# A change to a kernel

A Trainium2 kernel in raw Bass. Each change is traced through the code before it is run; then its result is given, and at the end why.

## The inputs

From the reference program:

~~~python
kernel_name = 'mk_xattn_ffn_d2_seqx_r8_7dc8a7'
~~~

The reference program's inputs, by name, type and shape:

~~~text
x: float32 [4, 256, 256]
itok_BxS_13_99985: int32 [4, 256]
ctx_2048: float32 [4, 256, 256]
itok_BxS_0_1023: int32 [4, 256]
L0_ffn_router_w: float32 [16, 256]
L0_ffn_w_gate: float32 [16, 256, 176]
L0_ffn_w_up: float32 [16, 256, 176]
L0_ffn_w_down: float32 [16, 176, 256]
L0_ffn_sh_gate: float32 [256, 704]
L0_ffn_sh_up: float32 [256, 704]
L0_ffn_sh_down: float32 [704, 256]
L0_ffn_sh_gate_w: float32 [256, 1]
L1_xattn_W_kvc: float32 [256, 64]
L1_xattn_W_dq: float32 [256, 96]
L1_xattn_W_uq: float32 [96, 2048]
L1_xattn_W_qr: float32 [96, 1024]
L1_xattn_W_uk: float32 [64, 2048]
L1_xattn_W_kr: float32 [64, 64]
L1_xattn_W_uv: float32 [64, 2048]
L1_xattn_W_o: float32 [2048, 256]
L1_ffn_w_gate: float32 [1024, 256]
L1_ffn_w_up: float32 [1024, 256]
L1_ffn_w_down: float32 [256, 1024]
~~~

## The kernel

This version passes the check below. Parts that the changes do not touch are left out, as marked.

~~~python
from contextlib import ExitStack
import numpy as np
import concourse.bass as bass
from concourse import mybir
F32 = mybir.dt.float32
F32R = mybir.dt.float32r
BF16 = mybir.dt.bfloat16
I32 = mybir.dt.int32
U32 = mybir.dt.uint32
ALU = mybir.AluOpType
ACT = mybir.ActivationFunctionType
AX_X = mybir.AxisListType.X
P = 128
BANK = 512
B, S, D = 4, 256, 256
N = B * S
NT = N // P
TB = S // P
KD = D // P
HALF = N // 2
# ... lines 21 to 29 left out
H, HD, R, KVC, QC = 16, 128, 64, 64, 96
NPAIR = H // 2
LOOKBACK = 8
NEG = -1e30
SM_SCALE = float(np.float32(1.0) / np.sqrt(np.float32(HD + R)))
FI = 1024
NF = FI // P
# ... lines 37 to 39 left out
K_ID = 0
K_ONE = K_ID + P
# ... lines 42 to 44 left out
K_HAD = K_KEY + S
K_IOTA = K_HAD + P
K_MHALF = K_IOTA + E
K_RND = K_MHALF + NT
K_END = K_RND + 2
def odd(a):
    return bin(a).count("1") % 2 == 1
def build(nc, x_d, tok_d, seg_d, ctxT_d, router_d, gu_d, dn_d, kvc_d, dq_d, uq_d, uk_d, uv_d, qr_d, qrs_d,
# ... lines 53 to 55 left out
    with ctx:
        def sb(name, shape, dt=F32, scope=ctx):
            return scope.enter_context(nc.sbuf_tensor(name, shape, dt))
        def sem(name):
            return ctx.enter_context(nc.semaphore(name))
        bank = [ctx.enter_context(nc.psum_tensor(f"bank{i}", [P, BANK], F32)) for i in range(8)]
        X = sb("X", [P, NT, D])
        const = sb("const", [P, K_END])
        ident = const[:, K_ID:K_ID + P]
        ones = const[:, K_ONE:K_ONE + P]
# ... lines 66 to 68 left out
        had1 = const[:, K_HAD:K_HAD + P]
# ... lines 70 to 73 left out
        nrnd = const[:, K_RND + 1:K_RND + 2]
# ... lines 75 to 83 left out
        hn = sb("hn", [P, 2, D])
# ... lines 85 to 91 left out
        bscale = sb("bscale", [P, 3])
        brec = sb("brec", [P, 3])
        ax, xinv, xrec = [sb(n, [P, NT]) for n in ("ax", "xinv", "xrec")]
# ... lines 95 to 104 left out
        m.update(place(4096,
                       {"wo": ([P, H, D], F32)},
                       {"bits": ([P, 3, 2048], BF16)}))
        m.update(place(2048,
                       {"ctxT": ([P, KD, N], F32)},
                       {"bias": ([P, NT, S], F32)}))
        m.update(place(2 * KD * N,
                       {"H_hi": ([P, KD, N], F32R),
                        "H_lo": ([P, KD, N], F32R)},
                       {"xr": ([P, NT, D], F32)}))
        m.update(place(10240 + 7168,
                       {"aq_hi": ([QC, NPAIR, 2 * P], F32R),
                        "aq_lo": ([QC, NPAIR, 2 * P], F32R),
                        "bq_hi": ([QC, NPAIR, P], F32R),
                        "bq_lo": ([QC, NPAIR, P], F32R),
                        "vo_hi": ([P, NPAIR, D], F32R),
                        "vo_lo": ([P, NPAIR, D], F32R),
# ... lines 122 to 125 left out
                       {"hpB_hi": ([P, NF, HALF], F32R),
                        "hpB_lo": ([P, NF, HALF], F32R)}))
        wo, bits, ctxT, bias, H_hi, H_lo, xr, K_hi, K_lo, V_hi, V_lo = [m[k] for k in (
            "wo bits ctxT bias H_hi H_lo xr K_hi K_lo V_hi V_lo").split()]
# ... lines 130 to 142 left out
            ssum = sb("ssum", [P, 2, 4], F32, late)
            srec = sb("srec", [P, 2, 4], F32, late)
            pT_hi = sb("pT_hi", [P, 2, 2, 2 * S], F32R, late)
            pT_lo = sb("pT_lo", [P, 2, 2, 2 * S], F32R, late)
            o_hi = sb("o_hi", [P, 2, S], F32R, late)
            o_lo = sb("o_lo", [P, 2, S], F32R, late)
        last = ExitStack()
# ... lines 150 to 162 stand in the diff
            fm = sb("fm", [P, NT], F32, last)
            fu = sb("fu", [P, NT], F32, last)
            fi = sb("fi", [P, NT], F32, last)
            fr = sb("fr", [P, NT], F32, last)
            fs = sb("fs", [P, NT], F32, last)
            fo = sb("fo", [P, NT], F32, last)
        gu_raw = sb("gu_raw", [P, 2, 4 * P])
        dn_raw = sb("dn_raw", [P, 2, D])
        first = ExitStack()
        with first:
# ... lines 173 to 177 left out
            qr = sb("qr", [QC, NPAIR, 2 * R], F32, first)
            qrs = sb("qrs", [QC, NPAIR, 2 * R], F32, first)
# ... lines 180 to 187 left out
            with one:
                h1n = sb("h1n", [P, 2, D], F32, one)
                hT_hi = sb("hT_hi", [P, 2, KD, P], F32R, one)
                hT_lo = sb("hT_lo", [P, 2, KD, P], F32R, one)
                asel = sb("asel", [P, 2, D], F32, one)
                asil = sb("asil", [P, 2, D], F32, one)
                gpr = sb("gpr", [P, 2, D], F32, one)
# ... lines 195 to 201 left out
        with moe:
            gu_hi = sb("gu_hi", [P, 2, 4 * P], F32R, moe)
            gu_lo = sb("gu_lo", [P, 2, 4 * P], F32R, moe)
            dn_hi = sb("dn_hi", [P, 2, D], F32R, moe)
            dn_lo = sb("dn_lo", [P, 2, D], F32R, moe)
            sgB = sb("sgB", [P, N], F32, moe)
            combB = sb("combB", [P, 2, N], F32, moe)
            gsil = sb("gsil", [P, 2, HALF], F32, moe)
            gup = sb("gup", [P, 2, HALF], F32, moe)
            hid = sb("hid", [P, 2, HALF], F32, moe)
            hid_hi = sb("hid_hi", [P, 4, HALF], F32R, moe)
            hid_lo = sb("hid_lo", [P, 4, HALF], F32R, moe)
# ... lines 214 to 243 left out
        (ht3_p, ht3_a, ht3_v, qc_p, qc_a, qc_v, ab_p, rot_v, qm_v, qa_g, qh_a, ql_g, s_p, sm_v, nm_v, ex_a, rc_v,
         pn_g, pn_a, pt_p, ph_a, pl_v, o_p, oh_a, ol_v, y_p, x3_v) = [sem(n) for n in (
             "ht3_p ht3_a ht3_v qc_p qc_a qc_v ab_p rot_v qm_v qa_g qh_a ql_g s_p sm_v nm_v ex_a rc_v "
             "pn_g pn_a pt_p ph_a pl_v o_p oh_a ol_v y_p x3_v").split()]
        (had_a, hads_a, xa_v, xi_v, xs_v, xr_v, xt_p, xq_a, dg_v, db_p, db_a, bg_p, bu_p, bt_v, bs_a, bh_v, bhh_a,
         bhl_g, f_p, f1_a, ff_v, fm_v, fsc_v, fr_a, fc_v, ft_p, ft_a, fo_p, x4_v, outd) = [sem(n) for n in (
             "had_a hads_a xa_v xi_v xs_v xr_v xt_p xq_a dg_v db_p db_a bg_p bu_p bt_v bs_a bh_v bhh_a "
             "bhl_g f_p f1_a ff_v fm_v fsc_v fr_a fc_v ft_p ft_a fo_p x4_v outd").split()]
        block = ctx.enter_context(nc.Block())
        PREP = ([("kvT", n) for n in range(2)] + [("K", eo, n, ab) for eo in range(2) for n in range(2) for ab in range(2)]
                + [("V",)] + [("M", n) for n in range(2)] + [("VO", n) for n in range(NPAIR // 2)])
        NPREP = len(PREP)
        VT = 8
        UNITS = 2 * NCH
# ... lines 258 to 265 stand in the diff
            eng.matmul(out, w_hi, m_hi, start=first, stop=False, **kw)
            eng.matmul(out, w_hi, m_lo, start=False, stop=False, **kw)
            return eng.matmul(out, w_lo, m_hi, start=False, stop=last, **kw)
        @block.sync
        def _(sp):
            for i in range(2):
                sp.dma_start(X[:, 4 * i:4 * i + 4, :], x_d[:, 4 * i:4 * i + 4, :]).then_inc(xin[i], 16)
# ... lines 273 to 327 left out
            for t in range(NT):
                sp.wait_ge(x4_v, t + 1)
                sp.dma_start(out_d[t * P:(t + 1) * P, :], X[:, t, :]).then_inc(outd, 16)
            sp.wait_ge(outd, 16 * NT)
        @block.gpsimd
        def _(pool):
# ... lines 334 to 364 left out
            def share01(i):
# ... lines 366 to 369 left out
                pool.tensor_tensor(pr[:, r, 0:2, :], pr[:, r, 0:2, :],
                                   srec[:, r, 0:2].unsqueeze(2).to_broadcast([P, 2, S]), ALU.mult).then_inc(pn_g, 1)
            def q_add(i):
                r = i % 2
                pool.wait_ge(rot_v, i + 1)
                pool.wait_ge(qm_v, i + 1)
# ... lines 376 to 399 left out
            for v in range(2 * NF):
                pool.wait_ge(bhh_a, v + 1)
                n, c = divmod(v, NF)
                pool.tensor_tensor(hp_lo[n][:, c, :], hp[:, v % 2, :], hp_hi[n][:, c, :].bitcast(F32), ALU.subtract
                                   ).then_inc(bhl_g, 1)
        @block.scalar
        def _(act):
# ... lines 407 to 409 left out
            def copy(out, in_):
                return act.activation(out, in_, ACT.Copy)
            for k in range(KD):
                act.wait_ge(ctxin[k], 16)
                copy(ctx_hi[:, k, :], ctxT[:, k, :]).then_inc(cx_a, 1)
            act.wait_ge(tin, 48)
            copy(rw_hi[:, :, :], rw[:, :, :]).then_inc(rw_a, 1)
# ... lines 417 to 433 left out
            def hi_h(t, tp, ta, bk):
                act.wait_ge(tp, t + 1)
                copy(H_hi[:, :, t * P:(t + 1) * P],
                     bk[:, 0:D].rearrange("p (k q) -> p k q", k=KD)).then_inc(ta, 1)
# ... lines 438 to 449 left out
            copy(dq_hi[:, :, :], dq[:, :, :]).then_inc(wsp_a, 1)
            act.wait_ge(wq_in[2], 32)
            copy(aq_hi[:, :, R:3 * R], qr[:, :, :])
            copy(bq_hi[:, :, :], qrs[:, :, :]).then_inc(wsp_a, 1)
            for u, unit in enumerate(PREP):
                b = prep_bank(u)
                if unit[0] == "K":
                    _, eo, n, ab = unit
                    if ab:
                        act.wait_ge(kk_v, 2 * eo + n + 1)
                        copy(K_hi[:, eo, n * HALF:(n + 1) * HALF], kA[:, n, :]).then_inc(kh_a, 1)
                    continue
                act.wait_ge(pps_p, u + 1)
                if unit[0] == "kvT":
                    copy(kvT_hi[:, unit[1] * HALF:(unit[1] + 1) * HALF], b[0:KVC, :]).then_inc(pevac_a, 1)
                if unit[0] == "V":
                    act.wait_ge(vz_v, 1)
                    copy(V_hi[:, :, KVC:2 * KVC], b[:, :].rearrange("p (t c) -> p t c", t=NT)).then_inc(pevac_a, 1)
                if unit[0] == "M":
# ... lines 469 to 471 left out
                    copy(aq_hi[:, js, 3 * R:4 * R], src[:, :, 1, :]).then_inc(pevac_a, 1)
                if unit[0] == "VO":
                    copy(vo_hi[:, 2 * unit[1]:2 * unit[1] + 2, :], b[:, :].rearrange("p (j d) -> p j d", j=2)
                         ).then_inc(pevac_a, 1)
            def hi_gu(c):
# ... lines 477 to 479 left out
                copy(gu_hi[:, c % 2, :], gu_raw[:, c % 2, :]).then_inc(gh_a, 1)
            def hi_dn(c):
# ... lines 482 to 484 left out
                copy(dn_hi[:, c % 2, :], dn_raw[:, c % 2, :]).then_inc(dh_a, 1)
            act.wait_ge(pfree_v, NPREP)
            hi_gu(0)
            for n in range(2):
                act.wait_ge(z_p, n + 1)
                act.activation(sgB[:, n * HALF:(n + 1) * HALF], bank[4 + n][:, :], ACT.Tanh, scale=0.5
# ... lines 491 to 496 left out
            def hi_hid(v):
# ... lines 498 to 500 left out
                copy(hid_hi[:, v % 4, :], hid[:, v % 2, :]).then_inc(hh_a, 1)
            def ternary_round(i):
                act.wait_ge(bsc_v, i + 1)
                act.activation(bw[:, :], bw[:, :], ACT.Identity, bias=rnd[:, :], scale=brec[:, i:i + 1]
                               ).then_inc(bits_a, 1)
            def ternary_end(i):
                act.wait_ge(bc_v, i + 1)
                act.activation(bits[:, i, :], bw[:, :], ACT.Identity, bias=nrnd[:, :]).then_inc(bt_a, 1)
# ... lines 509 to 525 left out
            def hi_q(b_):
                act.wait_ge(qc_p, b_ + 1)
                copy(q_hi[:, b_ * S:(b_ + 1) * S], bank[3][0:QC, 0:S]).then_inc(qc_a, 1)
# ... lines 529 to 532 left out
            def hi_Q(i):
                act.wait_ge(qa_g, 2 * (i + 1))
                if i >= 2:
                    act.wait_ge(s_p, 2 * (i - 1))
                copy(Q_hi[:, i % 2, :], Q[:, i % 2, :]).then_inc(qh_a, 1)
            def exps(i):
# ... lines 539 to 541 left out
                for z in range(4):
                    e = act.activation(pr[:, i % 2, z, :], sc[:, i % 2, z, :], ACT.Exp, bias=nmax[:, i % 2, z:z + 1],
                                       scale=SM_SCALE, accum_out=ssum[:, i % 2, z:z + 1])
                    if z % 2:
                        e.then_inc(ex_a, 1)
            def share23(i):
                act.wait_ge(rc_v, 2 * i + 2)
                for z in range(2, 4):
                    e = act.activation(pr[:, i % 2, z, :], pr[:, i % 2, z, :], ACT.Copy,
                                       scale=srec[:, i % 2, z:z + 1])
                e.then_inc(pn_a, 1)
            def hi_p(i):
                for h in range(2):
                    act.wait_ge(pt_p, 2 * i + h + 1)
                    if i >= 2:
                        act.wait_ge(o_p, i - 1)
                    copy(pT_hi[:, i % 2, h, :], bank[4 + h][:, :]).then_inc(ph_a, 1)
            def hi_o(i):
                act.wait_ge(o_p, i + 1)
# ... lines 561 to 566 stand in the diff
                if 0 <= i - 1 < PAIRS:
                    hi_Q(i - 1)
                if 0 <= i - 3 < PAIRS:
                    exps(i - 3)
# ... lines 571 to 589 stand in the diff
            def hi_b(v):
                n, c = divmod(v, NF)
                act.wait_ge(bh_v, v + 1)
                copy(hp_hi[n][:, c, :], hp[:, v % 2, :]).then_inc(bhh_a, 1)
            def f_copy(t):
                act.wait_ge(f_p, 2 * (t + 1))
                if t >= 2:
                    act.wait_ge(ff_v, 2 * (t - 1))
                copy(f1[:, t % 2, :], bank[5][:, :]).then_inc(f1_a, 1)
            def f_round(t):
                act.wait_ge(fsc_v, t + 1)
                act.activation(F[:, t % 2, :], F[:, t % 2, :], ACT.Identity, bias=rnd[:, :], scale=fs[:, t:t + 1]
                               ).then_inc(fr_a, 1)
            def f_bits(t):
                for z in range(2):
                    act.wait_ge(ft_p, 2 * t + z + 1)
                    if t >= 2:
                        act.wait_ge(fo_p, t - 1)
# ... lines 608 to 625 stand in the diff
                return pe.transpose(out, in_, ident)
            def turn1(t):
                pe.wait_ge(hn_v, t + 1)
                if t >= 1:
                    pe.wait_ge(hT_v, t)
                for k in range(KD):
                    e = turn(bank[0][:, k * P:(k + 1) * P], h1n[:, t % 2, k * P:(k + 1) * P])
                e.then_inc(hT_p, 1)
            def turn2(t):
# ... lines 635 to 637 left out
                for k in range(KD):
                    e = turn(bank[1][:, k * P:(k + 1) * P], gpr[:, t % 2, k * P:(k + 1) * P])
                e.then_inc(gT_p, 1)
            def product1(t, b0, w_hi, w_lo, ready, free, done):
                pe.wait_ge(ready, t + 1)
                for z in range(2):
                    if t >= 1:
                        pe.wait_ge(free, NE0 * (t - 1) + 2 * z + 2)
                    cols = slice(z * BANK, (z + 1) * BANK)
                    for k in range(KD):
                        out = bank[b0 + z][:, :]
                        pe.matmul(out, w_hi[:, t % 2, k, :], ctx_hi[:, k, cols], start=(k == 0), stop=False)
                        pe.matmul(out, w_hi[:, t % 2, k, :], ctx_lo[:, k, cols], start=False, stop=False)
                        e = pe.matmul(out, w_lo[:, t % 2, k, :], ctx_hi[:, k, cols], start=False, stop=(k == KD - 1))
                    e.then_inc(done, 1)
            def turn3(t, ready, free, done, bk):
# ... lines 654 to 656 left out
                for k in range(KD):
                    e = turn(bk[:, k * P:(k + 1) * P], hn[:, t % 2, k * P:(k + 1) * P])
# ... lines 659 to 688 left out
            for u, unit in enumerate(PREP):
# ... lines 690 to 692 left out
                if unit[0] == "kvT":
                    cols = slice(unit[1] * HALF, (unit[1] + 1) * HALF)
                    for k in range(KD):
                        e = split3(pe, b[:, :], kvc_hi[:, k, :], kvc_lo[:, k, :], ctx_hi[:, k, cols],
                                   ctx_lo[:, k, cols], k == 0, k == KD - 1)
                elif unit[0] == "K":
                    _, eo, n, ab = unit
                    pe.wait_ge(kvT_v, n + 1)
                    cols = slice(n * HALF, (n + 1) * HALF)
                    e = split3(pe, b[:, :], kr_hi[:, 2 * eo + ab, :], kr_lo[:, 2 * eo + ab, :], kvT_hi[:, cols],
                               kvT_lo[:, cols], True, True)
                elif unit[0] == "V":
# ... lines 705 to 709 left out
                elif unit[0] == "M":
# ... lines 711 to 721 left out
            def shared_gate(n):
                for k in range(KD):
                    cols = slice(n * HALF, (n + 1) * HALF)
# ... lines 725 to 727 left out
            def gate_up(v):
                c, n = divmod(v, 2)
                pe.wait_ge(gl_g, c + 1)
                cols = slice(n * HALF, (n + 1) * HALF)
# ... lines 732 to 772 left out
            for t in range(NT):
# ... lines 774 to 777 left out
                if t % 2:
                    b_ = t // 2
                    pe.wait_ge(ht3_v, t + 1)
                    if b_ >= 1:
                        pe.wait_ge(qc_v, b_)
                    cols = slice(b_ * S, (b_ + 1) * S)
                    for k in range(KD):
                        e = split3(pe, bank[3][0:QC, 0:S], dq_hi[:, k, :], dq_lo[:, k, :],
                                   H_hi[:, k, cols], H_lo[:, k, cols], k == 0, k == KD - 1)
                    e.then_inc(qc_p, 1)
            pe.wait_ge(qc_v, B)
            pe.wait_ge(x2_v, NT)
            def queries(i):
                b_, j = divmod(i, NPAIR)
                cols = slice(b_ * S, (b_ + 1) * S)
                if i >= 1:
                    pe.wait_ge(qm_v, i)
                for h in range(2):
                    w = slice(h * P, (h + 1) * P)
                    split3(pe, bank[0][:, h * S:(h + 1) * S], aq_hi[:, j, w], aq_lo[:, j, w], q_hi[:, cols],
                           q_lo[:, cols], True, True)
                if i >= 1:
                    pe.wait_ge(rot_v, i)
                split3(pe, bank[1][:, 0:S], bq_hi[:, j, :], bq_lo[:, j, :], q_hi[:, cols], q_lo[:, cols], True, True
                       ).then_inc(ab_p, 1)
            def scores(i):
                b_, r = i // NPAIR, i % 2
                pe.wait_ge(ql_g, i + 1)
                for h in range(2):
                    if i >= 1:
                        pe.wait_ge(sm_v, 4 * (i - 1) + 2 * h + 2)
                    for u in range(TB):
                        w = slice(h * S + u * P, h * S + (u + 1) * P)
                        cols = slice(b_ * S, (b_ + 1) * S)
                        e = split3(pe, bank[2 + h][:, u * S:(u + 1) * S], Q_hi[:, r, w], Q_lo[:, r, w],
                                   K_hi[:, h, cols], K_lo[:, h, cols], True, True)
                    e.then_inc(s_p, 1)
            def turn_p(i):
                for h in range(2):
# ... lines 817 to 819 left out
                    for kc in range(TB):
                        for u in range(TB):
                            e = turn(bank[4 + h][:, kc * S + u * P:kc * S + (u + 1) * P],
                                     pr[:, i % 2, 2 * h + u, kc * P:(kc + 1) * P])
                    e.then_inc(pt_p, 1)
            def values(i):
                b_, r = i // NPAIR, i % 2
                if i >= 1:
                    pe.wait_ge(ol_v, i)
                for h in range(2):
                    pe.wait_ge(pl_v, 2 * i + h + 1)
                    c0 = 0 if h else KVC
                    for kc in range(TB):
                        w = (slice(None), TB * b_ + kc, slice(c0, c0 + P))
                        cols = slice(kc * S, (kc + 1) * S)
                        e = split3(pe, bank[6][:, 0:S], V_hi[w], V_lo[w], pT_hi[:, r, h, cols],
                                   pT_lo[:, r, h, cols], h == 0 and kc == 0, h == 1 and kc == TB - 1)
                e.then_inc(o_p, 1)
            def outputs(i):
                (b_, j), r = divmod(i, NPAIR), i % 2
                pe.wait_ge(ol_v, i + 1)
                if j == 0 and b_ >= 1:
                    pe.wait_ge(x3_v, TB * b_)
                for u in range(TB):
                    w = slice(u * P, (u + 1) * P)
                    e = split3(pe, bank[7][:, u * D:(u + 1) * D], o_hi[:, r, w], o_lo[:, r, w],
# ... lines 846 to 851 stand in the diff
                if i < PAIRS:
                    queries(i)
                if 0 <= i - 2 < PAIRS:
                    scores(i - 2)
                if 0 <= i - 4 < PAIRS:
# ... lines 857 to 884 stand in the diff
                n, x = divmod(t, NT // 2)
                tile = slice(x * P, (x + 1) * P)
                for z in range(2):
                    if t >= 1:
                        pe.wait_ge((ff_v, f1_a)[z], (2 * t, t)[z])
                    for r in range(4):
                        m_ = had[:, r, :, :].rearrange("p q j -> p (q j)")
                        pe.matmul(bank[4 + z][:, :], hp_hi[n][:, 4 * z + r, tile], m_, start=(r == 0), stop=False)
                        e = pe.matmul(bank[4 + z][:, :], hp_lo[n][:, 4 * z + r, tile], m_, start=False, stop=(r == 3))
# ... lines 894 to 925 stand in the diff
            def link(ins):
                links[0] += 1
                ins.then_inc(ch_v, 1)
                dve.wait_ge(ch_v, links[0])
            def lo(out, in_, hi):
                return dve.tensor_tensor(out, in_, hi.bitcast(F32), ALU.subtract)
            def copy(out, in_):
                return dve.tensor_copy(out, in_)
            dve.wait_ge(tin, 48)
            for e_ in range(3):
                link(dve.tensor_scalar(ge[:, e_, :], tok[:, :], float((e_ + 1) * PER_EXPERT), None, ALU.is_ge))
            dve.tensor_scalar(pick[:, 0, :], ge[:, 0, :], -1.0, 1.0, ALU.mult, ALU.add)
            dve.tensor_tensor(pick[:, 1, :], ge[:, 0, :], ge[:, 1, :], ALU.subtract)
            dve.tensor_tensor(pick[:, 2, :], ge[:, 1, :], ge[:, 2, :], ALU.subtract)
            copy(pick[:, 3, :], ge[:, 2, :])
            copy(segf[:, 0, :], seg[:, :])
            link(dve.tensor_scalar(segf[:, 1, :], seg[:, :], float(-LOOKBACK), None, ALU.add))
            def moments(l, t):
                link(dve.bn_stats(stats[:, t, :], X[:, t, :]))
                link(dve.bn_aggr(mv[:, l, t, :], stats[:, t, :]))
            def normal(out, l, t):
                return dve.tensor_scalar(out, X[:, t, :], mv[:, l, t, 0:1], rstd[:, l, t:t + 1], ALU.subtract,
                                         ALU.mult)
# ... lines 949 to 960 left out
            def lo1(t):
                dve.wait_ge(hT_a, t + 1)
                lo(hT_lo[:, t % 2, :, :], bank[0][:, 0:D].rearrange("p (k q) -> p k q", k=KD),
                   hT_hi[:, t % 2, :, :]).then_inc(hT_v, 1)
            def select(t, out, b0, made, done, first_in):
                for e_ in range(NE0):
                    dve.wait_ge(made, 2 * t + e_ // 2 + 1)
                    src = bank[b0 + e_ // 2][:, (e_ % 2) * D:(e_ % 2 + 1) * D]
                    if e_ == 0 and first_in is None:
                        ins = dve.tensor_scalar(out, src, pick[:, 0, t:t + 1], None, ALU.mult)
                    else:
                        ins = dve.scalar_tensor_tensor(out=out, in0=src, scalar=pick[:, e_, t:t + 1], in1=out,
                                                       op0=ALU.mult, op1=ALU.add)
# ... lines 974 to 977 left out
            def gprod(t):
# ... lines 979 to 981 left out
                dve.tensor_tensor(gpr[:, t % 2, :], asil[:, t % 2, :], asel[:, t % 2, :], ALU.mult
                                  ).then_inc(gpr_v, 1)
            def lo2(t):
                dve.wait_ge(gT_a, t + 1)
                lo(gT_lo[:, t % 2, :, :], bank[1][:, 0:D].rearrange("p (k q) -> p k q", k=KD),
                   gT_hi[:, t % 2, :, :]).then_inc(gT_v, 1)
            def x1(t):
                select(t, X[:, t, :], 4, mm2_p, x1_v, X)
# ... lines 990 to 996 left out
            def lo_h(t, ta, tv, bk):
                dve.wait_ge(ta, t + 1)
                tile = slice(t * P, (t + 1) * P)
                lo(H_lo[:, :, tile], bk[:, 0:D].rearrange("p (k q) -> p k q", k=KD),
# ... lines 1001 to 1030 left out
            for u, unit in enumerate(PREP):
                b = prep_bank(u)
                if unit[0] == "K":
# ... lines 1034 to 1042 left out
                    dve.tensor_tensor(dst[:, n, :].rearrange("p (b s) -> p b s", b=2),
                                      b[:, :].rearrange("p (b s) -> p b s", b=2),
                                      table.unsqueeze(1).to_broadcast([P, 2, S]), ALU.mult).then_inc(pfree_v, 1)
                    if ab:
# ... lines 1047 to 1050 left out
                        cols = slice(n * HALF, (n + 1) * HALF)
# ... lines 1052 to 1055 left out
                if unit[0] == "kvT":
                    cols = slice(unit[1] * HALF, (unit[1] + 1) * HALF)
# ... lines 1058 to 1073 left out
            copy(logit[:, :, :], bank[7][:, 0:NT * E].rearrange("p (t e) -> p t e", t=NT)).then_inc(lg_v, 1)
# ... lines 1075 to 1078 left out
            def routing():
# ... lines 1080 to 1098 left out
                dve.tensor_tensor(comb[:, :, :], comb[:, :, :], rsum[:, :].unsqueeze(2).to_broadcast([P, NT, E]),
                                  ALU.mult).then_inc(cmb_v, 1)
            def hidden(v):
# ... lines 1102 to 1106 left out
                if v < 2:
                    dve.wait_ge(sg_a, v + 1)
                    half = sgB[:, v * HALF:(v + 1) * HALF]
                    dve.tensor_scalar(half, half, 0.5, 0.5, ALU.mult, ALU.add).then_inc(sg_v, 1)
# ... lines 1111 to 1127 left out
            def see(t):
                link(dve.tensor_scalar(bias[:, t, :], keyix, segf[:, 0, t:t + 1], NEG, ALU.is_gt, ALU.mult))
                link(dve.tensor_scalar(sbias[:, :], keyix, segf[:, 1, t:t + 1], NEG, ALU.is_lt, ALU.mult))
                dve.tensor_tensor(bias[:, t, :], bias[:, t, :], sbias[:, :], ALU.add).then_inc(bias_v, 1)
                dve.wait_ge(bias_v, t + 1)
            for v in range(UNITS + 1):
                if v == 4:
                    routing()
                if v == VT:
                    for z in range(2):
                        dve.wait_ge(cbt_p, 1)
                        copy(combT[:, z * BANK:(z + 1) * BANK], bank[2 * (v % 2) + z][0:E, :]).then_inc(cbt_v, 1)
# ... lines 1140 to 1148 left out
                if v in (13, 21, 29):
                    i = (v - 13) // 8
                    dve.wait_ge(btot_g, i + 1)
                    link(dve.tensor_scalar(bscale[:, i:i + 1], btot[:, i:i + 1], 1.0 / (FI * D), EPS, ALU.mult,
                                           ALU.max))
                    dve.reciprocal(brec[:, i:i + 1], bscale[:, i:i + 1]).then_inc(bsc_v, 1)
# ... lines 1155 to 1160 left out
            def x2(t):
                dve.wait_ge(down_p, UNITS - 1 + t // (NT // 2))
                link(dve.tensor_tensor(X[:, t, :], X[:, t, :], bank[4 + t // 2][:, (t % 2) * D:(t % 2 + 1) * D],
# ... lines 1164 to 1171 left out
            def lo_q(b_):
                dve.wait_ge(qc_a, b_ + 1)
                cols = slice(b_ * S, (b_ + 1) * S)
                lo(q_lo[:, cols], bank[3][0:QC, 0:S], q_hi[:, cols]).then_inc(qc_v, 1)
# ... lines 1176 to 1186 left out
            def rotate(i):
# ... lines 1188 to 1191 left out
                dve.tensor_tensor(rot[:, r, :], bank[1][:, 0:S], sin1, ALU.mult).then_inc(rot_v, 1)
                dve.tensor_tensor(Q[:, r, :], bank[0][:, :], cos2, ALU.mult).then_inc(qm_v, 1)
            def masked(i, h):
                b_, r = i // NPAIR, i % 2
                if i >= 2:
                    dve.wait_ge(ex_a, 2 * (i - 2) + h + 1)
                dve.wait_ge(s_p, 2 * i + h + 1)
                for u in range(TB):
                    z = 2 * h + u
                    dve.tensor_tensor_reduce(sc[:, r, z, :], bank[2 + h][:, u * S:(u + 1) * S],
                                             bias[:, TB * b_ + u, :], 1.0, -3.0e38, ALU.add, ALU.max,
                                             smax[:, r, z:z + 1]).then_inc(sm_v, 1)
                if h:
                    dve.wait_ge(sm_v, 4 * (i + 1))
                    dve.tensor_scalar(nmax[:, r, :], smax[:, r, :], -SM_SCALE, None, ALU.mult).then_inc(nm_v, 1)
# ... lines 1207 to 1216 left out
            def x3(b_):
                dve.wait_ge(y_p, NPAIR * (b_ + 1))
                for u in range(TB):
                    t = TB * b_ + u
                    dve.tensor_tensor(X[:, t, :], X[:, t, :], bank[7][:, u * D:(u + 1) * D], ALU.add
                                      ).then_inc(x3_v, 1)
            def moments4(t):
                dve.wait_ge(x3_v, t + 1)
                moments(3, t)
                dve.tensor_scalar(vare[:, 3, t:t + 1], mv[:, 3, t, 1:2], EPS, None, ALU.add).then_inc(ln_v, 1)
            def quantise(t):
                dve.wait_ge(ln_p, 1 + 2 * NT + t + 1)
                link(normal(hn[:, t % 2, :], 3, t))
                link(dve.tensor_reduce(ax[:, t:t + 1], hn[:, t % 2, :], AX_X, ALU.max, apply_absolute_value=True))
                link(dve.tensor_scalar(xinv[:, t:t + 1], ax[:, t:t + 1], EPS, 1.0 / QB, ALU.max, ALU.mult))
                link(dve.reciprocal(xrec[:, t:t + 1], xinv[:, t:t + 1]))
# ... lines 1233 to 1239 stand in the diff
                    rotate(i)
                if 0 <= i - 3 < PAIRS:
                    inverse(i - 3, 0)
                    inverse(i - 3, 1)
                if 0 <= i - 2 < PAIRS:
                    masked(i - 2, 0)
                    masked(i - 2, 1)
                if 0 <= i - 4 < PAIRS:
                    lo_o(i - 4)
                if i >= X3_LAG:
# ... lines 1250 to 1279 stand in the diff
                dve.wait_ge(f1_a, t + 1)
                if t >= 2:
                    dve.wait_ge(ft_p, 2 * (t - 1))
# ... lines 1283 to 1288 stand in the diff
                link(dve.tensor_scalar(fi[:, t:t + 1], fm[:, t:t + 1], 1.0 / QB, None, ALU.mult))
                link(dve.reciprocal(fr[:, t:t + 1], fi[:, t:t + 1]))
                dve.tensor_tensor(fs[:, t:t + 1], fr[:, t:t + 1], fu[:, t:t + 1], ALU.mult).then_inc(fsc_v, 1)
            def clip(t):
                dve.wait_ge(fr_a, t + 1)
                dve.tensor_scalar(F[:, t % 2, :], F[:, t % 2, :], ROUND - QB, ROUND + QB - 1.0, ALU.max, ALU.min
                                  ).then_inc(fc_v, 1)
# ... lines 1296 to 1315 stand in the diff
    k[:, K_ONE:K_ONE + P] = 1.0
    half = R // 2
    inv = (np.float32(1.0) / np.float32(10000.0) ** (np.arange(half, dtype=np.float32) / np.float32(half)))
    ang = np.arange(S, dtype=np.float32)[:, None] * inv.astype(np.float32)
    cos, sin = np.cos(ang).T.astype(np.float32), np.sin(ang).T.astype(np.float32)
    cos, sin = np.concatenate([cos, cos]), np.concatenate([-sin, sin])
    k[0:R, K_COS:K_COS + S] = 1.0
# ... lines 1323 to 1325 left out
    k[:, K_SIN:K_SIN + S] = np.concatenate([sin, sin])
    k[:, K_KEY:K_KEY + S] = np.arange(S)
    k[:, K_HAD:K_HAD + P] = [[-1.0 if odd(a & b) else 1.0 for b in range(P)] for a in range(P)]
    k[:, K_IOTA:K_IOTA + E] = np.arange(E)
# ... lines 1330 to 1333 left out
def kernel(x, itok_BxS_13_99985, ctx_2048, itok_BxS_0_1023, L0_ffn_router_w, L0_ffn_w_gate, L0_ffn_w_up,
# ... lines 1335 to 1339 left out
    a = np.asarray
    c = np.ascontiguousarray
# ... lines 1342 to 1346 left out
    def columns(w, shared):
        w, shared = a(w), a(shared)
        pad = np.zeros((D, C_SH * P - I_SH), shared.dtype)
        flat = np.concatenate([shared, pad, w.transpose(1, 0, 2).reshape(D, E * I_MOE)], axis=1)
        return flat.reshape(KD, P, NCH, P).transpose(2, 1, 0, 3)
    gu = np.stack([columns(L0_ffn_w_gate, L0_ffn_sh_gate), columns(L0_ffn_w_up, L0_ffn_sh_up)], axis=2)
    down = a(L0_ffn_sh_down)
    dn = np.concatenate([down, np.zeros((C_SH * P - I_SH, D), down.dtype), a(L0_ffn_w_down).reshape(E * I_MOE, D)])
# ... lines 1355 to 1357 left out
    wo = a(L1_xattn_W_o).reshape(H, HD, D).transpose(1, 0, 2)
    qr = a(L1_xattn_W_qr).reshape(QC, NPAIR, 2, R)
    half = R // 2
    qrs = np.concatenate([qr[..., half:], qr[..., :half]], axis=-1)[:, :, ::-1, :]
    krw = a(L1_xattn_W_kr)
    krs = np.concatenate([krw[:, half:], krw[:, :half]], axis=-1)
    eye, zero = np.eye(KVC, dtype=krw.dtype), np.zeros((KVC, R), krw.dtype)
    kr = np.stack([np.concatenate(z, axis=1) for z in ((eye, krw), (zero, krs), (krw, eye), (krs, zero))], axis=1)
    kvc = np.concatenate([rows(L1_xattn_W_kvc), np.zeros((P, KD, P - KVC), np.float32)], axis=2)
    router = np.concatenate([a(L0_ffn_router_w).T, np.tile(a(L0_ffn_sh_gate_w), (1, P))], axis=1)
    bits = np.stack([rows(a(L1_ffn_w_gate).T).reshape(P, 2048), rows(a(L1_ffn_w_up).T).reshape(P, 2048),
                     rows(a(L1_ffn_w_down).T).reshape(P, 2048)])
    arrays = {
        "x": a(x).reshape(NT, P, D).transpose(1, 0, 2), "tok": by_token(itok_BxS_13_99985),
        "seg": by_token(itok_BxS_0_1023), "ctxT": rows(a(ctx_2048).reshape(N, D).T),
        "router": rows(router), "gate_up": gu.reshape(NCH, P, 4 * P), "down": dn.reshape(NCH, P, D),
        "kvc": kvc, "dq": rows(L1_xattn_W_dq), "uq": uq, "uk": uk, "uv": uv, "qr": qr.reshape(QC, NPAIR, 2 * R),
        "qrs": qrs.reshape(QC, NPAIR, 2 * R), "kr": kr, "wo": wo, "bits": bits, "consts": constants(),
# ... lines 1376 to 1380 left out
    out = nc.dram_tensor("out_dram", (N, D), F32, kind="ExternalOutput").ap()
    build(nc, *args, out)
    r = run_bass_kernel_spmd(nc, [arrays], core_ids=[0])
    return r.results[0]["out_dram"].reshape(B, S, D)
~~~

## The check

Each version is built for the chip and then run in the instruction-level simulator with its race detector on. The run must end, and the outputs must be finite and agree with the reference within bounds. A version can fail by a data race, a semaphore race, a deadlock, NaN or inf, wrong values, a read of memory that it has not written, or a refusal by the build. The simulator fills memory that was never written with NaN and refuses most reads of bytes that still belong to an earlier tile. The race detector takes semaphore waits and drains, with what follows from them, as order. Queue order serves between TensorE's matmuls and transposes, except in the row-tile case below; on another engine it does not order a compute instruction's write after an earlier compute instruction's read, whatever the distance. It also counts as data races, when nothing orders them, two engines on one PSUM bank and 32-partition quadrant, reads included; two matmuls from different row tiles of one tiling mode into one bank and quadrant; and two Pool instructions in which different Q7 cores both read or both write the same 16 partitions, the cores being counted from each operand's start partition. A wait on an engine's compute instruction covers its earlier compute instructions. Most reads of SBUF or PSUM bytes last written under another tensor's name are refused, padding included.

## Change 1, to the kernel above

~~~diff
--- before.py
+++ after.py
@@ -150,13 +150,13 @@
         with last:
             xqT = sb("xqT", [P, KD, N], BF16, last)
             invB = sb("invB", [P, N], F32, last)
+            diag = sb("diag", [P, 2, P], F32, last)
+            had = sb("had", [P, 4, 4, P], F32R, last)
             gt = sb("gt", [P, 2, BANK], F32, last)
-            diag = gt[:, :, 0:P]
             gsl = sb("gsl", [P, 2, BANK], F32, last)
             hp = sb("hp", [P, 2, BANK], F32, last)
             hp_hi = [sb("hpA_hi", [P, NF, HALF], F32R, last), m["hpB_hi"]]
             hp_lo = [sb("hpA_lo", [P, NF, HALF], F32R, last), m["hpB_lo"]]
-            had = sb("had", [P, 4, 4, P], F32R, last)
             f1 = sb("f1", [P, 2, BANK], F32, last)
             F = sb("F", [P, 2, FI], F32, last)
             fqT = sb("fqT", [P, 2, NF, P], BF16, last)
@@ -258,8 +258,20 @@
         PAIRS = B * NPAIR
         X3_LAG = NPAIR - 1 + 6
         SLOTS = X3_LAG + (B - 1) * NPAIR + 2
-        TRANS = [NF + 1 + 2 * t for t in range(NT // 2)] + [2 * NF + 1 + t for t in range(NT // 2)]
-        LAST_SLOTS = TRANS[-1] + 4
+        TURN_SLOT = {PAIRS + 1 + t // 2: (t - t % 2, t - t % 2 + 1) for t in range(NT - TB)}
+        HAD_SLOT = PAIRS + 3
+        LATE_TURN = 3
+        AHEAD = NF + 2
+        def units_after(t):
+            return [v for v in range(AHEAD + 2 * t, AHEAD + 2 * t + 2) if v < 2 * NF]
+        def unit_bank(v, g):
+            return 2 * (v % 3 if v < NF else v % 2) + g
+        def last_in_bank(v):
+            return max((w for w in range(v) if unit_bank(w, 0) == unit_bank(v, 0)), default=None)
+        def x_bank(t):
+            return t % 2 if t < NT - TB else 6 + t % 2
+        def final_bank(t):
+            return 6 if t < TB else t % 2
         def prep_bank(u):
             return bank[2 + u % 4]
         def split3(eng, out, w_hi, w_lo, m_hi, m_lo, first, last, **kw):
@@ -561,6 +573,18 @@
                 if i >= 2:
                     act.wait_ge(y_p, i - 1)
                 copy(o_hi[:, i % 2, :], bank[6][:, 0:S]).then_inc(oh_a, 1)
+            def signs():
+                act.wait_ge(s_p, 2 * PAIRS)
+                for r in range(4):
+                    for q in range(4):
+                        e = act.activation(had[:, r, q, :], had1, ACT.Copy, scale=-1.0 if odd(r & q) else 1.0)
+                e.then_inc(had_a, 1)
+            def bits_x(t):
+                bk = bank[x_bank(t)]
+                act.wait_ge(xt_p, t + 1)
+                act.activation(xqT[:, :, t * P:(t + 1) * P], bk[:, 0:D].rearrange("p (k q) -> p k q", k=KD),
+                               ACT.Identity, bias=nrnd[:, :]).then_inc(xq_a, 1)
+                copy(invB[:, t * P:(t + 1) * P], bk[:, D:D + P]).then_inc(xq_a, 1)
             for i in range(SLOTS):
                 if 0 <= i - 4 < PAIRS:
                     hi_p(i - 4)
@@ -571,19 +595,10 @@
                     share23(i - 3)
                 if 0 <= i - 4 < PAIRS:
                     hi_o(i - 4)
-            act.wait_ge(x3_v, NT)
-            sign = [[odd(r & q) for q in range(4)] for r in range(4)]
-            for r in range(4):
-                for q in range(4):
-                    e = act.activation(had[:, r, q, :], had1, ACT.Copy, scale=-1.0 if sign[r][q] else 1.0)
-            e.then_inc(had_a, 1)
-            for t in range(NT):
-                act.wait_ge(xt_p, t + 1)
-                act.activation(xqT[:, :, t * P:(t + 1) * P],
-                               bank[t % 2][:, 0:D].rearrange("p (k q) -> p k q", k=KD), ACT.Identity,
-                               bias=nrnd[:, :]).then_inc(xq_a, 1)
-                act.wait_ge(db_p, t + 1)
-                copy(invB[:, t * P:(t + 1) * P], bank[2 + t % 2][:, 0:P]).then_inc(db_a, 1)
+                for t in TURN_SLOT.get(i, ()):
+                    bits_x(t)
+                if i == HAD_SLOT:
+                    signs()
             def silu_b(v):
                 act.wait_ge(bt_v, v + 1)
                 act.activation(gsl[:, v % 2, :], gt[:, v % 2, :], ACT.Silu, scale=bscale[:, 0:1]).then_inc(bs_a, 1)
@@ -608,18 +623,25 @@
                     act.activation(fqT[:, t % 2, 4 * z:4 * z + 4, :],
                                    bank[6 + z][:, :].rearrange("p (c q) -> p c q", c=4), ACT.Identity,
                                    bias=nrnd[:, :]).then_inc(ft_a, 1)
-            for z in range(LAST_SLOTS):
-                if z < 2 * NF:
-                    silu_b(z)
-                if 1 <= z <= 2 * NF:
-                    hi_b(z - 1)
-                for t in range(NT):
-                    if z == TRANS[t]:
-                        f_copy(t)
-                    if z == TRANS[t] + 1:
-                        f_round(t)
-                    if z == TRANS[t] + 2:
-                        f_bits(t)
+            silu_b(0)
+            for v in range(1, AHEAD):
+                silu_b(v)
+                hi_b(v - 1)
+                if v == LATE_TURN:
+                    for t in range(NT - TB, NT):
+                        bits_x(t)
+            hi_b(AHEAD - 1)
+            for t in range(NT + 1):
+                if t < NT:
+                    f_copy(t)
+                if t >= 1:
+                    f_bits(t - 1)
+                if t < NT:
+                    f_round(t)
+                for v in units_after(t):
+                    silu_b(v)
+                for v in units_after(t):
+                    hi_b(v)
         @block.tensor
         def _(pe):
             def turn(out, in_):
@@ -846,6 +868,18 @@
                                vo_hi[:, j, :], vo_lo[:, j, :], j == 0 and u == 0, j == NPAIR - 1,
                                skip_group_check=True)
                 e.then_inc(y_p, 1)
+            def turn_x(t):
+                bk = bank[x_bank(t)]
+                pe.wait_ge(xr_v, t + 1)
+                pe.wait_ge(dg_v, t + 1)
+                if t < TB:
+                    pe.wait_ge(qm_v, PAIRS)
+                    pe.wait_ge(rot_v, PAIRS)
+                elif t < NT - TB:
+                    pe.wait_ge(xq_a, 2 * (t - 1))
+                for k in range(KD):
+                    turn(bk[:, k * P:(k + 1) * P], xr[:, t, k * P:(k + 1) * P])
+                pe.matmul(bk[:, D:D + P], ones, diag[:, t % 2, :], start=True, stop=True).then_inc(xt_p, 1)
             for i in range(SLOTS):
                 if 0 <= i - 4 < PAIRS:
                     turn_p(i - 4)
@@ -857,28 +891,19 @@
                     values(i - 4)
                 if 0 <= i - 5 < PAIRS:
                     outputs(i - 5)
-            for t in range(NT):
-                pe.wait_ge(xr_v, t + 1)
-                if t >= 2:
-                    pe.wait_ge(xq_a, t - 1)
-                for k in range(KD):
-                    e = turn(bank[t % 2][:, k * P:(k + 1) * P], xr[:, t, k * P:(k + 1) * P])
-                e.then_inc(xt_p, 1)
-                pe.wait_ge(dg_v, t + 1)
-                if t >= 2:
-                    pe.wait_ge(db_a, t - 1)
-                pe.matmul(bank[2 + t % 2][:, 0:P], ones, diag[:, t % 2, :], start=True, stop=True).then_inc(db_p, 1)
-            pe.wait_ge(xq_a, NT)
-            pe.wait_ge(db_a, NT)
+                for t in TURN_SLOT.get(i, ()):
+                    turn_x(t)
             def products(v):
                 n, c = divmod(v, NF)
                 cols = slice(n * HALF, (n + 1) * HALF)
+                before = last_in_bank(v)
+                pe.wait_ge(xq_a, 2 * NT if n else 2 * (NT - TB))
                 for g in range(2):
-                    if v >= 2:
-                        pe.wait_ge((bt_v, bh_v)[g], v - 1)
+                    if before is not None:
+                        pe.wait_ge((bt_v, bh_v)[g], before + 1)
                     for k in range(KD):
                         w = slice(k * FI + c * P, k * FI + (c + 1) * P)
-                        e = pe.matmul(bank[2 * (v % 2) + g][:, :], bits[:, g, w], xqT[:, k, cols], start=(k == 0),
+                        e = pe.matmul(bank[unit_bank(v, g)][:, :], bits[:, g, w], xqT[:, k, cols], start=(k == 0),
                                       stop=(k == KD - 1))
                     e.then_inc((bg_p, bu_p)[g], 1)
             def transform(t):
@@ -894,32 +919,44 @@
                     e.then_inc(f_p, 1)
             def turn_f(t):
                 pe.wait_ge(fc_v, t + 1)
+                if 1 <= t <= TB:
+                    pe.wait_ge(x4_v, t)
                 for z in range(2):
                     if t >= 1:
-                        pe.wait_ge((x4_v, ft_a)[z], (t, 2 * t)[z])
+                        pe.wait_ge(ft_a, 2 * t + z - 1)
                     for c in range(4):
                         e = turn(bank[6 + z][:, c * P:(c + 1) * P], F[:, t % 2, (4 * z + c) * P:(4 * z + c + 1) * P])
                     e.then_inc(ft_p, 1)
             def final(t):
                 pe.wait_ge(ft_a, 2 * (t + 1))
+                if TB <= t < 2 * TB:
+                    pe.wait_ge(bt_v, 2 * NF)
+                    pe.wait_ge(bh_v, 2 * NF)
+                elif t >= 2 * TB:
+                    pe.wait_ge(x4_v, t - 1)
                 for c in range(NF):
-                    e = pe.matmul(bank[6][:, 0:D], fqT[:, t % 2, c, :], bits[:, 2, c * D:(c + 1) * D],
+                    e = pe.matmul(bank[final_bank(t)][:, 0:D], fqT[:, t % 2, c, :], bits[:, 2, c * D:(c + 1) * D],
                                   start=(c == 0), stop=(c == NF - 1))
                 e.then_inc(fo_p, 1)
+            for v in range(AHEAD):
+                if v == LATE_TURN:
+                    for t in range(NT - TB, NT):
+                        turn_x(t)
+                products(v)
             pe.wait_ge(had_a, 1)
-            for z in range(LAST_SLOTS):
-                if z < 2 * NF:
-                    products(z)
-                for t in range(NT):
-                    if z == TRANS[t] + 2:
-                        final(t)
-                for t in range(NT):
-                    if z == TRANS[t]:
-                        pe.wait_ge(bhl_g, NF * (t // (NT // 2) + 1))
-                        transform(t)
-                for t in range(NT):
-                    if z == TRANS[t] + 1:
-                        turn_f(t)
+            pe.wait_ge(xq_a, 2 * NT)
+            for t in range(NT + 2):
+                if t < NT:
+                    pe.wait_ge(bhl_g, NF * (t // (NT // 2) + 1))
+                    transform(t)
+                if t >= 2:
+                    final(t - 2)
+                for v in units_after(t)[:1]:
+                    products(v)
+                if 1 <= t <= NT:
+                    turn_f(t - 1)
+                for v in units_after(t)[1:]:
+                    products(v)
         @block.vector
         def _(dve):
             links = [0]
@@ -1233,7 +1270,11 @@
                 link(dve.tensor_scalar(xr[:, t, :], hn[:, t % 2, :], xrec[:, t:t + 1], ROUND, ALU.mult, ALU.add))
                 dve.tensor_scalar(xr[:, t, :], xr[:, t, :], ROUND - QB, ROUND + QB - 1.0, ALU.max, ALU.min
                                   ).then_inc(xr_v, 1)
-            for i in range(SLOTS + 2):
+            def diagonal(t):
+                if t >= 2:
+                    dve.wait_ge(xt_p, t - 1)
+                dve.tensor_scalar(diag[:, t % 2, :], ident, xinv[:, t:t + 1], None, ALU.mult).then_inc(dg_v, 1)
+            for i in range(X3_LAG + NPAIR * (B - 1) + 1):
                 if 0 <= i - 4 < PAIRS:
                     lo_p(i - 4)
                 if i < PAIRS:
@@ -1250,30 +1291,26 @@
                     b_, w = divmod(i - X3_LAG, NPAIR)
                     if w == 0:
                         x3(b_)
-                    if w in (0, 1):
+                    if w in (0, 1) and b_ < B - 1:
                         moments4(TB * b_ + w)
                     if w in (2, 3):
                         quantise(TB * b_ + w - 2)
-            for t in range(NT):
-                if t >= 2:
-                    dve.wait_ge(db_p, t - 1)
-                dve.tensor_scalar(diag[:, t % 2, :], ident, xinv[:, t:t + 1], None, ALU.mult).then_inc(dg_v, 1)
-            link(dve.tensor_scalar(fu[:, :], xinv[:, :], bscale[:, 1:2], float(1.0 / np.sqrt(FI)), ALU.mult,
-                                   ALU.mult))
+                for t in TURN_SLOT.get(i, ()):
+                    diagonal(t)
             def gate_b(v):
                 n, c = divmod(v, NF)
                 dve.wait_ge(bg_p, v + 1)
-                dve.wait_ge(db_a, NT)
+                dve.wait_ge(xq_a, NT * (n + 1))
                 if v >= 2:
                     dve.wait_ge(bs_a, v - 1)
-                dve.tensor_tensor(gt[:, v % 2, :], bank[2 * (v % 2)][:, :], invB[:, n * HALF:(n + 1) * HALF],
+                dve.tensor_tensor(gt[:, v % 2, :], bank[unit_bank(v, 0)][:, :], invB[:, n * HALF:(n + 1) * HALF],
                                   ALU.mult).then_inc(bt_v, 1)
             def up_b(v):
                 dve.wait_ge(bu_p, v + 1)
                 dve.wait_ge(bs_a, v + 1)
                 if v >= 2:
                     dve.wait_ge(bhl_g, v - 1)
-                dve.tensor_tensor(hp[:, v % 2, :], gsl[:, v % 2, :], bank[2 * (v % 2) + 1][:, :], ALU.mult
+                dve.tensor_tensor(hp[:, v % 2, :], gsl[:, v % 2, :], bank[unit_bank(v, 1)][:, :], ALU.mult
                                   ).then_inc(bh_v, 1)
             def butterfly(t):
                 r = t % 2
@@ -1283,6 +1320,8 @@
                 for z, op in enumerate((ALU.add, ALU.subtract)):
                     ins = dve.tensor_tensor(F[:, r, z * BANK:(z + 1) * BANK], bank[4][:, :], f1[:, r, :], op)
                     ins.then_inc(ff_v, 1)
+            def feature_scale(t):
+                r = t % 2
                 dve.wait_ge(ff_v, 2 * (t + 1))
                 link(dve.tensor_reduce(fm[:, t:t + 1], F[:, r, :], AX_X, ALU.max, apply_absolute_value=True))
                 link(dve.tensor_scalar(fm[:, t:t + 1], fm[:, t:t + 1], fu[:, t:t + 1], EPS, ALU.mult, ALU.max))
@@ -1296,20 +1335,35 @@
             def x4(t):
                 link(dve.tensor_scalar(fo[:, t:t + 1], fi[:, t:t + 1], bscale[:, 2:3], None, ALU.mult))
                 dve.wait_ge(fo_p, t + 1)
-                dve.scalar_tensor_tensor(out=X[:, t, :], in0=bank[6][:, 0:D], scalar=fo[:, t:t + 1],
+                dve.scalar_tensor_tensor(out=X[:, t, :], in0=bank[final_bank(t)][:, 0:D], scalar=fo[:, t:t + 1],
                                          in1=X[:, t, :], op0=ALU.mult, op1=ALU.add).then_inc(x4_v, 1)
-            for z in range(LAST_SLOTS):
-                if z < 2 * NF:
-                    gate_b(z)
-                if 1 <= z <= 2 * NF:
-                    up_b(z - 1)
-                for t in range(NT):
-                    if z == TRANS[t] + 2:
-                        x4(t)
-                    if z == TRANS[t] + 1:
-                        clip(t)
-                    if z == TRANS[t]:
-                        butterfly(t)
+            last_tiles = range(NT - TB, NT)
+            for t in last_tiles:
+                moments4(t)
+            for t in last_tiles:
+                quantise(t)
+            for t in last_tiles:
+                diagonal(t)
+            link(dve.tensor_scalar(fu[:, :], xinv[:, :], bscale[:, 1:2], float(1.0 / np.sqrt(FI)), ALU.mult,
+                                   ALU.mult))
+            gate_b(0)
+            for v in range(1, AHEAD):
+                gate_b(v)
+                up_b(v - 1)
+            up_b(AHEAD - 1)
+            for t in range(NT + 2):
+                if t < NT:
+                    butterfly(t)
+                if t >= 2:
+                    x4(t - 2)
+                if t < NT:
+                    feature_scale(t)
+                for v in units_after(t):
+                    gate_b(v)
+                if t < NT:
+                    clip(t)
+                for v in units_after(t):
+                    up_b(v)
 def constants():
     k = np.zeros((P, K_END), np.float32)
     k[:, K_ID:K_ID + P] = np.eye(P)
~~~

### Trace

1. Hunks in order.
 - Buffers: `diag` gets its own [P,2,P] F32 tensor, `had` moves forward, `gt` moves behind both.
 - Constants: `TRANS` and `LAST_SLOTS` go; `TURN_SLOT`, `HAD_SLOT`, `AHEAD` and bank helpers arrive.
 - Scalar: `signs()` and `bits_x` move into the slot loop; the tail is reordered (`xq_a`, `had_a`).
 - Tensor: `turn_x` puts transposes and the diag product in one bank; `products` and `final` get new banks and waits, `turn_f` new waits.
 - Vector: `diagonal` enters the slots, the loop is shortened, `butterfly` splits off `feature_scale`, and the tail is reordered.

2. Numbers. PAIRS = 32, X3_LAG = 13, SLOTS = 39, NF = 8, AHEAD = 10. TURN_SLOT is 33:(0,1), 34:(2,3), 35:(4,5); HAD_SLOT is 35. `units_after`: t=0 gives 10,11; t=1 gives 12,13; t=2 gives 14,15; later none. Vector's slots run 0..37: `x3(3)` falls on 37, `lo_o(31)` on 35, `quantise(4)` and `quantise(5)` on 31 and 32. Tiles 6 and 7 get `moments4` and `quantise` once, after the loop. Nothing is dropped.

3. Can slot 33 deadlock? Tensor issues `scores(31)`, `values(29)`, `outputs(28)`, then `turn_x(0)`, which waits for `dg_v` 1. Vector reaches `diagonal(0)` after `masked(31)` (`s_p` 64, already issued) and `lo_o(29)`. Scalar does `exps(30)`, `share23(30)` and `hi_o(29)` before `bits_x(0)`. No wait points forward. In slot 34, `turn_x(2)` waits `xq_a` 2, met by both increments of `bits_x(0)`; `diagonal(2)` waits `xt_p` 1. Acyclic.

4. Banks of `turn_x`. Tiles 0 and 1 overwrite banks 0 and 1, last read by `rotate`; `pe.wait_ge(qm_v, PAIRS)` and the `rot_v` wait close that. Tiles 2 to 5 wait 2*(t-1), i.e. `bits_x(t-2)` complete. Tile 6 uses bank 6 and tile 7 bank 7: `dg_v` 7 follows `x3(3)` on Vector, which read bank 7 and waited `y_p` 32. That chain passes `ol_v` 32, hence the reads of bank 6. The diag product's start=True clears bits in the bank, not the transposed data, as the Trainium skill's PSUM page states; Scalar reads data.

5. Early writes into the `last` scope while `late` is live. Suspicion: `xqT`, `invB`, `diag` and `had` occupy bytes 0..4096, ..8192, ..9216 and ..17408 of a scope opened after `late`, so they may lie over `late` tensors still in use. The `late` head is left out (lines 130 to 142). What is visible: `q_hi` and `q_lo` would be 4096 bytes each, `rot` 2048, and `Q`, `Q_hi`, `Q_lo` 4096 each. If those come first, `xqT` and `invB` lie on the q pair, dead once Tensor has passed `queries(31)`, which `xt_p` covers. `diag` lies on `rot`: Vector's `masked(31)` waited `s_p` 64, behind `ql_g` 32, behind Pool's use. `had` lies on `rot`, `Q` and `Q_hi`, closed by `act.wait_ge(s_p, 2 * PAIRS)`. The printed lines show no conflict; the layout itself is unseen.

6. `gt`, `gsl`, `hp` and the rest are written after `gate_b(0)`, behind `x3(3)` and `y_p` 32, which transitively covers `turn_p`, `values`, `outputs` and the shares. Scalar's old reads of `sc` are ordered through `ex_a`, Vector, `bt_v`. Growth is 1 KiB in one scope.

7. `products`. Units 0..7 rotate over bank pairs 0/1, 2/3, 4/5; units 8 and on alternate 0/1 and 2/3. Unit 0 waits `xq_a` 12, so tiles 0..5 have left banks 0 and 1. Unit 1: banks 2 and 3 were read by `masked(31)`, before `dg_v` 6. Unit 2: banks 4 and 5 were released by `pl_v`, which `values(31)` waited for. Unit 3 follows unit 0 (`bt_v` 1, `bh_v` 1). Unit 8: `last_in_bank` is 6; unit 9: 7; unit 10: 8. All waits name the true predecessor. Half 0 reads tiles 0..3 and has `xq_a` 12; half 1 waits 16. `gate_b` waits 8 or 16, matching `invB`.

8. Late turns. Tensor does `turn_x(6)` and `turn_x(7)` before `products(3)`; Vector makes `diagonal(7)` before `gate_b(0)`. Scalar runs `silu_b(3)` and `hi_b(2)` before `bits_x(6)`; they need `bg_p` 4 and `bh_v` 3. `products(3)` needs only `xq_a` 12, so there is no circle. `products(8)` needs 16, supplied by then.

9. Tail, t=0. `transform(0)` takes banks 4 and 5, last used by unit 5; `bhl_g` 8 implies `up_b(7)`, hence those reads are over. `butterfly(0)` waits `f1_a` 1, issued after `hi_b(9)`. `products(10)` and `products(11)` need `bh_v` 9 and 10, from the prologue. `clip(0)` waits `fr_a` 1; Scalar's `f_round(0)` precedes `silu_b(10)`. `up_b(10)` waits `bs_a` 11, available.

10. t=2. Tensor: `transform(2)` (`ff_v` 4, `f1_a` 2), `final(0)` (`ft_a` 2, bank 6), `products(14)` (`bh_v` 13, from Vector t=1), `turn_f(1)`, waiting `x4_v` 1. Vector: `butterfly(2)` waits `ft_p` 2, from `turn_f(0)` at Tensor t=1, then `x4(0)`. Scalar: `f_copy(2)`, then `f_bits(1)`, which needs `turn_f(1)`. It resolves. Bank 6 is guarded twice, by `ft_a` 1 and `x4_v` 1; bank 7 by `ft_a` 2.

11. t=3 and later. `turn_f(2)` waits `x4_v` 2, so `final(1)`'s result is out of bank 6. `final(2)` and `final(3)` move to banks 0 and 1 after `bt_v` 16 and `bh_v` 16; `final(4)` waits `x4_v` 3, which is `x4(2)`. `transform(4)` needs `bhl_g` 16; units 14 and 15 were issued at t=2. Last trips: `turn_f(7)` and `f_bits(7)` at t=8, `final(7)` and `x4(7)` at t=9, within every range.

12. Reuse of small buffers. `silu_b(v)` overwrites what `up_b(v-2)` read: `gate_b(11)` comes after `up_b(9)`, `gate_b(12)` after `up_b(10)`, so `bt_v` covers it. `up_b(11)` waits `bhl_g` 10. `f_bits(t)` waits `fo_p` t-1 for `fqT`; `butterfly(t)` waits `ft_p` 2(t-1) for `F`. `fu` reads `xinv`, whose writes are linked, before `feature_scale`. `r` is set in the new function.

13. Removed waits: `x3_v` NT before the signs is replaced by `s_p`; `db_p` and `db_a` lose every printed user together. Pool's `ln_p` code is left out, but `ln_v` still rises in tile order.

14. Forecast: a pass. The riskiest access is the early write of `had` over attention buffers, closed by `act.wait_ge(s_p, 2 * PAIRS)` if the unseen layout is as sized. A data race there would be the likeliest failure.

Verdict before the run: it passes the check (chance of passing: 82 in 100).

### Result

The version passed the check.

## Why change 1 passed

A near version failed with a data race:

~~~text
PsumBankConflict: PSUM bank conflict (core 0): Activation READ(bank0) and the earlier PE WRITE(bank0) both use PSUM bank 0, partitions 0-31, and nothing orders them: the earlier instruction is PE instruction #3332 and engine Activation is only synchronized with PE instructions through #3321.
Prior Instruction I-6632 :  PE Matmult out=[dt.float32@bank0_set:[[512, 128], [1, 512]]] in=[dt.bfloat16@xqT_set+1024:[[2048, 128], [1, 512]], dt.bfloat16@bits_set+1024:[[6144, 128], [1, 128]]] start_tensor_calc=False stop_tensor_calc=True tile_size=(128, 128) tile_position=(0, 0)  update:S[bg_p]++1
[cut]
~~~

From that version to this one:

~~~diff
--- before.py
+++ after.py
@@ -898,5 +898,5 @@
                 cols = slice(n * HALF, (n + 1) * HALF)
                 before = last_in_bank(v)
-                pe.wait_ge(xq_a, NT * (n + 1))
+                pe.wait_ge(xq_a, 2 * NT if n else 2 * (NT - TB))
                 for g in range(2):
                     if before is not None:
~~~

The easiest break is the first unit of the last phase. `x_bank(t)` gives `t % 2` for tiles 0 to 5, so `turn_x(4)` and `turn_x(5)` fill banks 0 and 1, and `unit_bank(0, g)` gives the same two banks. `last_in_bank(0)` is `None`, so no `bt_v` or `bh_v` wait guards the unit. `bits_x` raises `xq_a` twice per tile; `pe.wait_ge(xq_a, 2 * NT if n else 2 * (NT - TB))` is 12 for the first half, so the reads of tiles 0 to 5 are complete.

The near version waited `NT * (n + 1)`, which is 8: tiles 0 to 3. That covers the columns of `xqT` that unit 0 reads, but not Scalar's reads of tiles 4 and 5 from the reused banks. The message fits: a matmul into `bank0` with `bits_set+1024` and `xqT_set+1024` is k = 1 of `products(0)`, raising `bg_p`. The Activation read of bank 0 is likely one of `bits_x(4)`'s two; the message does not name it.

The deciding rule is the check's and the message's: two engines on one PSUM bank and quadrant need an order. The Trainium skill's PSUM page also calls such overlap a hardware error. The near version on a chip: not run.

The trace in hindsight. The forecast was right. Two steps are loose, without harm to the verdict: step 6 puts the other writes after `gate_b(0)`, but `fu` is written before it, though still behind `x3(3)`; step 8 says that `products(3)` needs only `xq_a` 12, but it also waits for `bt_v` 1 and `bh_v` 1, as step 7 states. Step 7 decided it: "Unit 0 waits `xq_a` 12, so tiles 0..5 have left banks 0 and 1" is exactly the guard that the near version lacked, and 12 recounts as two increments for each of six tiles. Step 14 ranked the early write of `had` as riskiest instead; step 5 rested there on a guessed order of the left-out `late` tensors, as it stated. Step 13's remark on `ln_p` rests on left-out lines. The pass settles, for the simulator, the doubts about that layout and about `ln_p`; it does not show the layout itself.

To carry over. When a PSUM bank passes from one phase's tiles to the next phase's products, check that the wait counts every reader of the bank, not only the tiles whose data the product consumes.
